# Layer-0 factor products: all eight built on the Vector engine in a three-slot rotation, with the GpSimd share and the extra slot in the edge ring removed

A Trainium2 kernel in raw Bass, reviewed for correctness before it was run.

## The reference

~~~python
import numpy as np
import jax
import jax.numpy as jnp
def _softmax(x, axis=-1):
    return jax.nn.softmax(x, axis=axis)
def _gelu(x):
    return jax.nn.gelu(x, approximate=True)
def _silu(x):
    return jax.nn.silu(x)
def _sigmoid(x):
    return jax.nn.sigmoid(x)
def _layernorm(x, axis=-1, eps=1e-05):
    m = jnp.mean(x, axis=axis, keepdims=True)
    v = jnp.var(x, axis=axis, keepdims=True)
    return (x - m) / jnp.sqrt(v + eps)
def _scatter_add(tgt, idx, src, axis=0):
    return tgt.at[idx].add(src)
def _segment_sum(src, seg, n):
    return jax.ops.segment_sum(src, seg, n)
kernel_name = 'mk_adj_resnorm_d2_adj_r2_edbdba'
def setup_inputs(seed: int=0):
    np.random.seed(seed)
    _w = jnp.asarray
    def _rec_inputs():
        import jax
        import jax.numpy as jnp
        _gk = jax.random.key(seed)
        x = -0.0005207 + 1.001 * jax.random.normal(jax.random.fold_in(_gk, 1), (8192, 128), jnp.float32)
        _a = jax.random.bernoulli(jax.random.fold_in(_gk, 2), 0.000488281, (8192, 8192))
        _a = jnp.logical_or(_a, jnp.swapaxes(_a, -1, -2))
        _a = jnp.logical_or(_a, jnp.eye(8192, dtype=bool))
        adj = _a.astype(jnp.int32)
        return (x, adj)
    x, adj = _rec_inputs()
    def _L0_gnn_setup():
        import jax, jax.numpy as jnp
        import numpy as np
        ALPHA = 0.2
        MASK_VAL = -9000000000000000.0
        key = jax.random.key(seed)
        k1, k2, k3, k4 = jax.random.split(key, 4)
        N, Fin, Fout = (4096, 128, 128)
        h = jax.random.normal(k1, (N, Fin), dtype=jnp.float32)
        adj = jax.random.randint(k2, (N, N), 0, 2, dtype=jnp.int32)
        W = jax.random.normal(k3, (Fin, Fout), dtype=jnp.float32) * 0.06
        a = jax.random.normal(k4, (2 * Fout, 1), dtype=jnp.float32) * 0.06
        return {'h': h, 'adj': adj, 'W': W, 'a': a}
    _L0_gnn_all = _L0_gnn_setup()
    _L0_gnn_in = {k: v for k, v in _L0_gnn_all.items() if k in ('W', 'a')}
    del _L0_gnn_all
    def _L1_gnn_setup():
        import jax, jax.numpy as jnp
        import numpy as np
        N = 8192
        F_IN = 128
        F_OUT = 128
        key = jax.random.key(seed)
        k1, k2, k3 = jax.random.split(key, 3)
        x = jax.random.normal(k1, (N, F_IN), dtype=jnp.float32)
        adj = jax.random.randint(k2, (N, N), 0, 2, dtype=jnp.int32)
        stdv = np.sqrt(6.0 / (2 * F_IN + F_OUT)).astype(np.float32)
        weight = jax.random.uniform(k3, (2 * F_IN, F_OUT), dtype=jnp.float32, minval=-stdv, maxval=stdv)
        bias = jnp.zeros((F_OUT,), dtype=jnp.float32)
        return {'x': x, 'adj': adj, 'weight': weight, 'bias': bias}
    _L1_gnn_all = _L1_gnn_setup()
    _L1_gnn_in = {k: v for k, v in _L1_gnn_all.items() if k in ('weight', 'bias')}
    del _L1_gnn_all
    return {'x': x, 'adj': adj, 'L0_gnn_W': _L0_gnn_in['W'], 'L0_gnn_a': _L0_gnn_in['a'], 'L1_gnn_weight': _L1_gnn_in['weight'], 'L1_gnn_bias': _L1_gnn_in['bias']}
def reference(x, adj, L0_gnn_W, L0_gnn_a, L1_gnn_weight, L1_gnn_bias):
    import jax
    import jax.numpy as jnp
    def _L0_gnn_ref(h, adj, W, a):
        import jax, jax.numpy as jnp
        import numpy as np
        ALPHA = 0.2
        MASK_VAL = -9000000000000000.0
        Fout = W.shape[1]
        Wh = h @ W
        a1, a2 = (a[:Fout, 0], a[Fout:, 0])
        e = (Wh @ a1)[:, None] + (Wh @ a2)[None, :]
        e = jnp.where(e > 0, e, ALPHA * e)
        e = jnp.where(adj > 0, e, MASK_VAL)
        attention = jax.nn.softmax(e, axis=1)
        h_prime = attention @ Wh
        return jax.nn.elu(h_prime)
    def _L1_gnn_ref(x, adj, weight, bias):
        import jax, jax.numpy as jnp
        import numpy as np
        N = 8192
        F_IN = 128
        F_OUT = 128
        a = adj.astype(x.dtype)
        deg = jnp.sum(a, axis=1, keepdims=True)
        x1 = a @ x / deg
        n_x = jnp.concatenate([x1, x], axis=1)
        return n_x @ weight + bias
    x = _layernorm(x + _L0_gnn_ref(x, adj, L0_gnn_W, L0_gnn_a), axis=-1)
    x = _layernorm(x + _L1_gnn_ref(x, adj, L1_gnn_weight, L1_gnn_bias), axis=-1)
    return x
_drawn_inputs = setup_inputs
def setup_inputs(seed=0):
    import zlib
    import numpy as np
    out = dict(_drawn_inputs(seed))
    spreads = {'L1_gnn_bias': (0.0, 0.1)}
    factors = {}
    for name, (base, spread) in spreads.items():
        noise = np.random.default_rng([zlib.crc32(name.encode()), seed]).standard_normal(out[name].shape)
        drawn = base * np.exp(spread * noise) if base else spread * noise
        out[name] = jnp.asarray(drawn.astype(out[name].dtype))
    for name, factor in factors.items():
        out[name] = (out[name] * factor).astype(out[name].dtype)
    return out
~~~

## The kernel before

This version passed the check below.

Parts that the change does not touch are left out, as marked.

~~~python
from contextlib import ExitStack
import concourse.bass as bass
from concourse import mybir
ALU = mybir.AluOpType
ACT = mybir.ActivationFunctionType
AX = mybir.AxisListType
F32 = mybir.dt.float32
BF16 = mybir.dt.bfloat16
F16 = mybir.dt.float16
F8 = mybir.dt.float8e4
U16 = mybir.dt.uint16
I32 = mybir.dt.int32
P = 128
BITS = 16
WPT = P // BITS
TPG = 2
GROUP = TPG * P
WPG = TPG * WPT
UNIT = 16
HALF = 8
MASK_SLOTS = 8
EDGE_SLOTS = 4
EDGES = 0x4040
BIG = 2.0 ** 88
X_SCALE = 2.0 ** 11
E_SCALE = 2.0 ** 14
F8_ONE = 2.0 ** -9
WIDEST = 10.0
MASKED = 9e15
ADJ_SLOTS = 2
RING_1 = 4
EPS = 1e-5
ALPHA = 0.2
def adj_resnorm_kernel(nc, x, adj, w0, a0, w1, b1, consts, out):
    N, F = x.shape
    NG = N // GROUP
    NJ = N // P
    UPG = NJ // UNIT
    FD = F + 1
    ROW = 2 * FD
    XB = 4
    NX = NJ // XB
    COLS = UNIT * P
    WPU = UNIT * WPG
    s_dram = nc.dram_tensor("s_and_t", [2 * NJ, P], F32, kind="Internal").ap()
    wh_dram = nc.dram_tensor("wh_rows", [N, F], F32, kind="Internal").ap()
    x1_dram = nc.dram_tensor("x1_rows", [N, F], F32, kind="Internal").ap()
    parts_dram = nc.dram_tensor("x1_parts", [N, ROW], F16, kind="Internal").ap()
    ctx = ExitStack()
    with ctx:
        def sb(name, shape, dt):
            return ctx.enter_context(nc.sbuf_tensor(name, shape, dt))
        def sem(name):
            return ctx.enter_context(nc.semaphore(name))
# ... lines 55 to 79 left out
        ident = consts_sb[:, 0:P]
        s_col, t_col, t_big, e_col, f_col, u_col, v_col, y_col, uy_col, vy_col, e_den, f_den = \
            (cols[:, k, :] for k in range(12))
        t_max, _, wh_max, wh_one, neg_t, neg_ft, inv_wh, scale_e, ones, sum_x = (one[:, k:k + 1] for k in range(10))
        t_max, t_spread = top_low[:, 2:3], wide_one[:, 7:8]
        half_max, row_max, neg_max, half_sum, row_sum = (wide_one[:, a:b] for a, b in ((0, 2), (2, 3), (3, 4), (4, 6), (6, 7)))
        minus_half, inv_den, flag, var_eps, rstd, minus_mean, shift = (one[:, k:k + 2] for k in range(10, 24, 2))
        nd = row_sums[:, :, 0:FD]
        hidden = row_sums[:, :, 0:F]
        scaled = row_sums[:, :, FD:FD + F]
        exp_in = part_sums[:, :, 0:F]
        wh = words[:, NG // 2:, :].rearrange("p g w -> p (g w)").bitcast(F32)[:, 0:NJ * F]\
            .rearrange("p (j f) -> p j f", f=F)
        early = words[:, 2:NG // 2, :].rearrange("p g w -> p (g w)").bitcast(F32)
        sizes, at, early_of = dict(product=3 * UNIT * F, wq=F + 2, w_turn=P, a_sb=2,
                                   s_turn=P, sum_xb=P), 0, {}
        for name, size in sizes.items():
            early_of[name] = early[:, at:at + size]
            at += size
        early_products = early_of["product"].rearrange("p (k j f) -> p k j f", k=3, f=F)
        late_product = edge_ring[:, 2:4, :, :].rearrange("p s j r -> p (s j r)").bitcast(F32)\
            .rearrange("p (j f) -> p j f", f=F)
        product = [early_products[:, k, :, :] if k < 3 else late_product for k in (0, 1, 2, 3, 0, 1, 2, 0)]
        x_in = factors[:, 1, :, :].rearrange("p j r -> p (j r)").bitcast(F32)[:, 0:NJ * F]\
            .rearrange("p (k j f) -> p k j f", k=NX, f=F)
        x_t = early_products[:, 2, 0:2 * XB, :].rearrange("p (k j) f -> p k (j f)", k=2)
        wq, w_turn, a_sb, s_turn, sum_xb = (early_of[n] for n in ("wq", "w_turn", "a_sb", "s_turn", "sum_xb"))
        ring_1 = adj_ring[:, :, :, :].rearrange("p s t c -> p (s t c)").bitcast(U16)[:, 0:RING_1 * UNIT * P]\
            .rearrange("p (s j r) -> p s j r", s=RING_1, j=UNIT)
        ring_1_bytes = ring_1.bitcast(F8)
        turned = level_ring[:, 0, :, :].rearrange("p j r -> p (j r)").bitcast(F32)[:, 0:2 * TPG * P]
        acc = [ctx.enter_context(nc.psum_tensor(f"acc{k}", [P, 512], F32)) for k in range(2 * TPG)]
        pack_ps = [ctx.enter_context(nc.psum_tensor(f"pack_ps{k}", [P, 512], F32)) for k in range(2)]
        turn_ps = [ctx.enter_context(nc.psum_tensor(f"turn_ps{k}", [P, 512], F32)) for k in range(2)]
        consts_in, w0_in, a0_in, w1_in, bias_in = (sem(n) for n in "consts_in w0_in a0_in w1_in bias_in".split())
        x_in_sem = [sem(f"x_in{k}") for k in range(NX // 2)]
        adj_in = [sem("adj_in0"), sem("adj_in1")]
        s_row_in = [sem("s_row_in0"), sem("s_row_in1")]
        rows_in, rows1_in = sem("rows_in"), sem("rows1_in")
        parts_in = [sem(f"parts_in{k}") for k in range(NJ // HALF)]
        s_out, x1_out, parts_out, y_out = (sem(n) for n in "s_out x1_out parts_out y_out".split())
        pack_w_ok, ones_ok, half_ok, tail_ok = (sem(n) for n in "pack_w_ok ones_ok half_ok tail_ok".split())
        w0_turned, w_turn_ok, wa_made, wa_ok = (sem(n) for n in "w0_turned w_turn_ok wa_made wa_ok".split())
        x_turned, x_t_ok, wh_made, wh_ok, top_ok = (sem(n) for n in "x_turned x_t_ok wh_made wh_ok top_ok".split())
        s_turned, s_turn_ok, sum_x_ok, sum_xb_ok = (sem(n) for n in "s_turned s_turn_ok sum_x_ok sum_xb_ok".split())
        mean_made, mean_ok, one_row_ok = (sem(n) for n in "mean_made mean_ok one_row_ok".split())
        t_top_ok, t_max_ok, wh_one_ok, wh_max_ok = (sem(n) for n in "t_top_ok t_max_ok wh_one_ok wh_max_ok".split())
        neg_ok, y_ok_col, uy_ok, exp_cols_ok, t_big_ok = (sem(n) for n in "neg_ok y_col_ok uy_ok exp_cols_ok t_big_ok".split())
        guard_ok, inv_ok, scale_ok, den_ok, den_hi_ok = (sem(n) for n in "guard_ok inv_ok scale_ok den_ok den_hi_ok".split())
        ef_ok, product_ok, product_dve_ok, high_ok, e_low_ok, f_low_ok = (
            sem(n) for n in "ef_ok product_ok product_dve_ok high_ok e_low_ok f_low_ok".split())
        packed, words_ok, unpacked = (sem(n) for n in "packed words_ok unpacked".split())
        score_ok, mask_ok, mask_used, acc_done, neg_ready = (sem(n) for n in "score_ok mask_ok mask_used acc_done neg_ready".split())
        slot_free, masks_there, sums_read = (sem(n) for n in "slot_free masks_there sums_read".split())
        pos_copied, neg_added, nd_ok, flag_ok, full_ok, inv_den_ok, hidden_ok, exp_in_ok, exp_ok, elu_ok = (
            sem(n) for n in "pos_copied neg_added nd_ok flag_ok full_ok inv_den_ok hidden_ok exp_in_ok exp_ok elu_ok".split())
        y_ok, stats_ok, mv_ok, var_ok, rstd_ok, minus_ok, shift_ok, x1_ok, high_part, low_part = (
            sem(n) for n in "y_ok stats_ok mv_ok var_ok rstd_ok minus_ok shift_ok x1_ok high_part low_part".split())
        fill_ok, relu_ok, scaled_ok = sem("fill_ok"), sem("relu_ok"), sem("scaled_ok")
        (low_ok, spread_ok, wide_ok, wh_saved, wh_out, w_t_in, w_wh_in, w_adj_in, w_x_in, w_stored, w_parts_in, w_step,
         w_max, w_exp, w_turned, w_copied, w_sum, w_hidden, w_elu_in, w_elu, w_y, w_stats, w_mv, w_var, w_rstd, w_x1, w_high,
         w_low, w_masks) = (sem(n) for n in (
            "low_ok spread_ok wide_ok wh_saved wh_out w_t_in w_wh_in w_adj_in w_x_in w_stored w_parts_in w_step "
            "w_max w_exp w_turned w_copied w_sum w_hidden w_elu_in w_elu w_y w_stats w_mv w_var w_rstd w_x1 w_high "
            "w_low w_masks").split())
        mask1_ok, mask1_used, acc1_done, copied1, nd1_ok, inv1_ok, mean1_ok, turned1, turned1_ok, proj1_ok, xb1_ok = (
            sem(n) for n in ("mask1_ok mask1_used acc1_done copied1 nd1_ok inv1_ok mean1_ok turned1 turned1_ok "
                             "proj1_ok xb1_ok").split())
        y1_ok, stats1_ok, mv1_ok, var1_ok, rstd1_ok, out_ok = (
            sem(n) for n in "y1_ok stats1_ok mv1_ok var1_ok rstd1_ok out_ok".split())
        x_tiles = x.rearrange("(j p) f -> p j f", p=P)
        adj_tiles = adj.rearrange("(g p t) c -> g p t c", g=NG, t=TPG)
# ... lines 152 to 168 left out
        HC = N // 2
# ... lines 170 to 178 left out
        def _(sp):
            def load_adj(g, c):
                sp.wait_ge(packed, UPG * g + c + 1)
                sp.dma_start(adj_ring[:, c % ADJ_SLOTS, :, :], adj_tiles[g, :, :, c * COLS:(c + 1) * COLS])\
                    .then_inc(adj_in[c % ADJ_SLOTS], 16)
# ... lines 184 to 198 left out
            for k in range(NX // 2):
                sp.dma_start(x_in[:, 2 * k:2 * k + 2].rearrange("p k j f -> p (k j) f"),
                             x_tiles[:, 2 * XB * k:2 * XB * (k + 1), :]).then_inc(x_in_sem[k], 16)
            load_adj(0, 0)
            load_adj(0, 1)
# ... lines 204 to 214 left out
            with sp.If(wide > 0):
                sp.dma_start(wh_dram.rearrange("(j p) f -> p j f", p=P), wh).then_inc(wh_out, 16)
                sp.wait_ge(wh_out, 16)
            sp.sem_inc(wh_saved, 1)
# ... lines 219 to 234 left out
            GPH = HALF // TPG
# ... lines 236 to 251 left out
            with sp.If(wide > 0):
                for k in range(NJ // HALF):
                    sp.wait_ge(parts_in[k], 16)
                sp.wait_ge(mask1_ok, UPG)
                sp.sem_inc(w_max, 1)
                sp.sem_inc(w_y, 1)
# ... lines 258 to 266 left out
                sp.wait_ge(w_stored, 32 * (NJ + 1))
                sp.dma_start(factors[:, 0, :, :], parts_tiles).then_inc(w_parts_in, 16)
            def rows_1(g):
                sp.dma_start(rows_x[:, :, :], x1_rows[g]).then_inc(rows1_in, 16)
# ... lines 271 to 274 left out
            with sp.Fori(1, NG) as g:
                sp.wait_ge(turned1, g)
                sp.wait_ge(xb1_ok, g)
                rows_1(g)
                store_1(g - 1)
            store_1(NG - 1)
            sp.wait_ge(y_out, 16 * NG)
        @block.gpsimd
        def _(pool):
            pool.memset(minus_half, -0.5).then_inc(half_ok, 1)
            pool.wait_ge(t_top_ok, 1)
            pool.wait_ge(low_ok, 2)
            pool.partition_all_reduce(top_low[:, 2:4], top_low[:, 0:2], P, bass.bass_isa.ReduceOp.max).then_inc(t_max_ok, 1)
            pool.wait_ge(wh_one_ok, 1)
            pool.partition_all_reduce(wh_max, wh_one, P, bass.bass_isa.ReduceOp.max).then_inc(wh_max_ok, 1)
            def make_product(n, slot_free=None):
                c, k = n // 2, n % 2
                js = slice(c * UNIT, (c + 1) * UNIT)
                if slot_free is not None:
                    pool.wait_ge(slot_free, 1)
                pool.tensor_tensor(product[n], wh[:, js, :],
                                   (e_col, f_col)[k][:, js].unsqueeze(2).to_broadcast([P, UNIT, F]), ALU.mult)\
                    .then_inc(product_ok, 1)
            pool.wait_ge(ef_ok, 2)
            make_product(2)
            make_product(3)
            make_product(4, e_low_ok)
            make_product(5, f_low_ok)
            def inverse_deviation(n, mv_sem, var_sem, rstd_sem):
                pool.wait_ge(half_ok, 1)
                pool.wait_ge(mv_sem, n)
                pool.tensor_scalar(var_eps, mv[:, :, 1], EPS, None, ALU.add).then_inc(var_sem, TPG)
                pool.wait_ge(var_sem, n)
                pool.tensor_tensor(rstd, var_eps, minus_half, ALU.pow).then_inc(rstd_sem, TPG)
            def softmax_rows(g):
                pool.wait_ge(half_ok, 1)
                pool.wait_ge(neg_added, TPG * (g + 1))
                pool.tensor_tensor(nd, nd, row_sums[:, :, FD:ROW], ALU.add).then_inc(nd_ok, 1)
                for b in range(TPG):
                    pool.wait_ge(mean_ok, 1)
                    pool.wait_ge(flag_ok, g + 1)
                    pool.tensor_scalar(part_sums[:, b, 0:FD], mean_row[:, :], flag[:, b:b + 1], None, ALU.mult)\
                        .then_inc(fill_ok, 1)
                pool.wait_ge(fill_ok, TPG * (g + 1))
                pool.tensor_tensor(nd, nd, part_sums[:, :, 0:FD], ALU.add).then_inc(full_ok, 1)
                for b in range(TPG):
                    pool.wait_ge(half_ok, 1)
# ... lines 322 to 325 left out
                pool.wait_ge(hidden_ok, TPG * (g + 1))
                pool.tensor_scalar(exp_in, hidden, 0.0, None, ALU.min).then_inc(exp_in_ok, 1)
                pool.wait_ge(half_ok, 1)
                pool.wait_ge(exp_in_ok, g + 1)
# ... lines 330 to 339 left out
            def scale_and_shift(g):
                inverse_deviation(TPG * (g + 1), mv_ok, var_ok, rstd_ok)
                pool.tensor_scalar(minus_mean, mv[:, :, 0], -1.0, None, ALU.mult).then_inc(minus_ok, TPG)
                pool.wait_ge(minus_ok, TPG * (g + 1))
                pool.wait_ge(rstd_ok, TPG * (g + 1))
                pool.tensor_tensor(shift, minus_mean, rstd, ALU.mult).then_inc(shift_ok, TPG)
            def low_parts(g):
                pool.wait_ge(half_ok, 1)
                pool.wait_ge(x1_ok, TPG * (g + 1))
                pool.tensor_scalar(scaled, rows_y[:, :, :], X_SCALE, None, ALU.mult).then_inc(scaled_ok, 1)
                pool.wait_ge(scaled_ok, g + 1)
                pool.wait_ge(high_part, g + 1)
                pool.tensor_tensor(parts[:, :, FD:FD + F], scaled, parts[:, :, 0:F], ALU.subtract).then_inc(low_part, 1)
            def output_0(g, first=False):
                softmax_rows(g)
# ... lines 355 to 368 left out
        def _(act):
            act.wait_ge(consts_in, 16)
            act.activation(pack_w[:, :], consts_sb[:, P:P + WPT], ACT.Copy).then_inc(pack_w_ok, 1)
            act.wait_ge(w0_turned, 1)
            act.activation(w_turn, turn_ps[0][:, 0:P], ACT.Copy).then_inc(w_turn_ok, 1)
            act.wait_ge(wa_made, 1)
            act.activation(wq[:, F:F + 2], turn_ps[1][:, 0:2], ACT.Copy).then_inc(wa_ok, 1)
            def copy_turned(k):
                act.wait_ge(x_turned, k + 1)
# ... lines 378 to 381 left out
            def copy_words(g, c):
                act.wait_ge(packed, UPG * g + c + 1 + ADJ_SLOTS)
                act.activation(words[:, g, c * WPU:(c + 1) * WPU], pack_ps[c % 2][:, 0:WPU], ACT.Copy)\
                    .then_inc(words_ok, 1)
# ... lines 386 to 388 left out
            act.wait_ge(s_turned, 1)
            act.activation(s_turn, turn_ps[0][:, 0:P], ACT.Copy).then_inc(s_turn_ok, 1)
            copy_words(0, 0)
            copy_words(0, 1)
            act.wait_ge(neg_ok, 2)
            act.activation(e_col, t_col, ACT.Exp, bias=neg_t).then_inc(exp_cols_ok, 1)
            act.activation(f_col, t_col, ACT.Exp, bias=neg_ft, scale=ALPHA).then_inc(exp_cols_ok, 1)
            act.wait_ge(t_big_ok, 1)
            def scores(g, slot, h, first=False):
# ... lines 398 to 415 left out
            def high_parts(g, first=False):
# ... lines 417 to 419 left out
                else:
                    act.wait_ge(parts_out, 16 * g)
                act.activation(parts[:, :, 0:F], rows_y[:, :, :], ACT.Copy, scale=X_SCALE).then_inc(high_part, 1)
            def next_words(g, c, last=False):
                if not (last and c >= 2):
# ... lines 425 to 432 left out
            def group(g, slot, loads, second=False, last=False):
                act.wait_ge(s_row_in[slot], 16 * loads)
                for h in range(8):
                    scores(g, slot, h)
                    if second and h == UPG + 1:
                        act.wait_ge(wh_saved, 1)
                        act.wait_ge(e_low_ok, UPG)
                        act.wait_ge(f_low_ok, UPG)
                    if h % 2:
                        next_words(g, h // 2, last)
                    if h == 2:
                        copy_positive(g - 1, second)
                    if h == 4:
                        exponential(g - 1)
                    if h == 6:
                        normalise(g - 1, second)
                    if h == 7:
                        high_parts(g - 1, second)
            for c in range(UPG):
                for k in range(2):
                    if c == 0 or c == UPG - 1:
                        act.wait_ge(product_dve_ok, (0 if c == 0 else 2) + k + 1)
                    else:
                        act.wait_ge(product_ok, 2 * (c - 1) + k + 1)
                    act.activation(factors[:, k, c * UNIT:(c + 1) * UNIT, 0:F], product[2 * c + k], ACT.Copy)\
                        .then_inc(high_ok, 1)
                if c == 0:
                    act.wait_ge(s_row_in[0], 16)
                for h in (2 * c, 2 * c + 1):
                    scores(0, 0, h, True)
                if c == 0:
                    act.wait_ge(uy_ok, 2)
                    act.activation(u_col, uy_col, ACT.Exp).then_inc(exp_cols_ok, 1)
                    act.activation(v_col, vy_col, ACT.Exp).then_inc(exp_cols_ok, 1)
                next_words(0, c)
            group(1, 1, 1, second=True)
            with act.Fori(1, NG // 2 - 1) as n:
                group(2 * n, 0, n + 1)
                group(2 * n + 1, 1, n + 1)
            group(NG - 2, 0, NG // 2)
# ... lines 473 to 477 left out
            with act.If(is_wide(act) > 0):
                with act.Fori(0, NJ) as i:
# ... lines 480 to 483 left out
                    for q in range(NX):
                        act.wait_ge(w_turned, NX * i + q + 1)
                        act.wait_ge(w_sum, NX * i + q + 1)
                        act.activation(prob_t[q % 2], turn_ps[q % 2][:, :], ACT.Copy).then_inc(w_copied, 1)
                    act.wait_ge(w_elu_in, i + 1)
                    act.activation(mean_row[:, 0:F], mean_row[:, 0:F], ACT.Exp).then_inc(w_elu, 1)
                    act.wait_ge(w_x1, i + 1)
                    act.activation(parts[:, 0, 0:F], rows_y[:, 0, :], ACT.Copy, scale=X_SCALE).then_inc(w_high, 1)
            def copy_sums(g, first=False):
                if first:
# ... lines 494 to 496 left out
                act.wait_ge(acc1_done, g + 1)
                act.activation(part_sums[:, 0, :], acc[0][:, 0:ROW], ACT.Copy).then_inc(copied1, 1)
                act.wait_ge(mask1_used, UPG * (g + 1) + RING_1)
                act.activation(part_sums[:, 1, :], acc[1][:, 0:ROW], ACT.Copy).then_inc(copied1, 1)
            def copy_turned_1(g, first=False):
                act.wait_ge(turned1, g + 1)
                if not first:
                    act.wait_ge(proj1_ok, g)
                act.activation(turned, turn_ps[0][:, :], ACT.Copy).then_inc(turned1_ok, 1)
            copy_sums(0, True)
            copy_turned_1(0, True)
# ... lines 508 to 511 left out
        def _(pe):
# ... lines 513 to 539 left out
            def packable(g, c, first=False):
                pe.wait_ge(adj_in[c % ADJ_SLOTS], 16 * (UPG // ADJ_SLOTS * g + c // ADJ_SLOTS + 1))
                if not first:
                    pe.wait_ge(words_ok, UPG * g + c - 1)
            def pack(c):
                for j in range(UNIT):
# ... lines 546 to 569 left out
            def multiply(g, h, factors_in=False, first=False):
                pe.wait_ge(mask_ok, 8 * g + h + 1)
                pe.sem_inc(masks_there, 1)
                for a in range(2 * TPG):
                    b, neg = a // 2, a % 2
                    if factors_in and a < 2:
                        pe.wait_ge((e_low_ok, f_low_ok)[neg], h // 2 + 1)
                    if h == 0 and not first:
                        pe.wait_ge(neg_added if neg else pos_copied, TPG * (g - 1) + b + 1)
                        pe.sem_inc(sums_read, 1)
                    for j in range(HALF):
# ... lines 581 to 601 left out
            with pe.If(is_wide(pe) > 0):
# ... lines 603 to 622 left out
                pe.wait_ge(w_parts_in, 16)
                pe.wait_ge(w_masks, UPG)
            def multiply_1(g, c, first=False):
                pe.wait_ge(mask1_ok, UPG * g + c + 1)
                pe.sem_inc(masks_there, 1)
                for b in range(TPG):
                    if c == 0 and first:
                        pe.wait_ge(neg_added if b else pos_copied, TPG * (NG - 1) + 1)
                    elif c == 0:
                        pe.wait_ge(copied1, TPG * (g - 1) + b + 1)
# ... lines 633 to 676 left out
        def _(dve):
            dve.memset(ones, 1.0).then_inc(ones_ok, 1)
            dve.memset(mean_row[:, F:FD], 1.0).then_inc(one_row_ok, 1)
            dve.memset(parts[:, :, F:FD], 1.0).then_inc(tail_ok, 1)
            dve.memset(parts[:, :, ROW - 1:ROW], 0.0).then_inc(tail_ok, 1)
            def copy_wh(k):
# ... lines 683 to 702 left out
            dve.wait_ge(low_ok, 1)
            dve.tensor_scalar(top_low[:, 1:2], top_low[:, 1:2], -1.0, None, ALU.mult).then_inc(low_ok, 1)
            dve.wait_ge(top_ok, NX)
            dve.tensor_reduce(wh_one, wh_top[:, :], AX.X, ALU.max).then_inc(wh_one_ok, 1)
            dve.tensor_scalar(t_big, t_col, -BIG, None, ALU.mult).then_inc(t_big_ok, 1)
            dve.wait_ge(x_t_ok, NX)
            dve.tensor_reduce(sum_x, x_sums[:, :], AX.X, ALU.add).then_inc(sum_x_ok, 1)
            dve.wait_ge(sum_x_ok, 1)
            dve.tensor_scalar(sum_xb, ident, 0.0, sum_x, ALU.mult, ALU.add).then_inc(sum_xb_ok, 1)
            dve.wait_ge(t_max_ok, 1)
            dve.tensor_scalar(neg_t, t_max, -1.0, None, ALU.mult).then_inc(neg_ok, 1)
            dve.tensor_scalar(neg_ft, t_max, -ALPHA, None, ALU.mult).then_inc(neg_ok, 1)
            dve.tensor_scalar(t_spread, t_max, top_low[:, 3:4], None, ALU.add).then_inc(spread_ok, 1)
            dve.wait_ge(spread_ok, 1)
            dve.tensor_scalar(wide_flag[:, :], t_spread, WIDEST, None, ALU.is_gt).then_inc(wide_ok, 1)
            dve.wait_ge(wh_max_ok, 1)
            dve.tensor_scalar(wh_one, wh_max, 1e-30, None, ALU.max).then_inc(guard_ok, 1)
            dve.wait_ge(guard_ok, 1)
            dve.reciprocal(inv_wh, wh_one).then_inc(inv_ok, 1)
            dve.wait_ge(inv_ok, 1)
            dve.tensor_scalar(scale_e, inv_wh, E_SCALE, None, ALU.mult).then_inc(scale_ok, 1)
            dve.wait_ge(exp_cols_ok, 2)
            dve.wait_ge(scale_ok, 1)
            for col, den in ((e_col, e_den), (f_col, f_den)):
                dve.tensor_scalar(den, col, E_SCALE, None, ALU.mult).then_inc(den_ok, 1)
                dve.tensor_scalar(col, col, scale_e, None, ALU.mult).then_inc(ef_ok, 1)
            def make_product(n):
                c, k = n // 2, n % 2
                js = slice(c * UNIT, (c + 1) * UNIT)
                dve.wait_ge(ef_ok, k + 1)
                dve.tensor_tensor(product[n], wh[:, js, :],
                                  (e_col, f_col)[k][:, js].unsqueeze(2).to_broadcast([P, UNIT, F]), ALU.mult)\
                    .then_inc(product_dve_ok, 1)
            make_product(0)
            make_product(1)
            dve.tensor_scalar(y_col, s_col, t_max, None, ALU.add).then_inc(y_ok_col, 1)
            dve.wait_ge(den_ok, 2)
            for k, den in enumerate((e_den, f_den)):
                dve.tensor_copy(factors[:, k, :, F], den).then_inc(den_hi_ok, 1)
            dve.wait_ge(y_ok_col, 1)
            dve.tensor_scalar(uy_col, y_col, 1.0 - ALPHA, 0.0, ALU.mult, ALU.min).then_inc(uy_ok, 1)
            dve.tensor_scalar(vy_col, y_col, ALPHA - 1.0, 0.0, ALU.mult, ALU.min).then_inc(uy_ok, 1)
            dve.wait_ge(den_hi_ok, 2)
            for k, den in enumerate((e_den, f_den)):
                dve.tensor_tensor(factors[:, k, :, ROW - 1], den, factors[:, k, :, F], ALU.subtract)\
                    .then_inc(den_hi_ok, 1)
            def unpack(g, c, ring, slot, bits=range(BITS // 2)):
                src = words[:, g, c * WPU:(c + 1) * WPU].rearrange("p (j w) -> p j w", j=UNIT)
                dst = ring[:, slot, :, :]
                for k in bits:
                    to = dst[:, :, k * WPG:(k + 1) * WPG]
                    if k < 7:
                        d = dve.tensor_scalar(to, src, 6 - k, EDGES, ALU.logical_shift_left, ALU.bitwise_and)
                    else:
                        d = dve.tensor_scalar(to, src, k - 6, EDGES, ALU.logical_shift_right, ALU.bitwise_and)
                return d
            def masks(g, c, output=None, second=False):
                dve.wait_ge(mask_used, 8 * g + 2 * c + 2)
                dve.wait_ge(words_ok, UPG * g + c + 1)
                if output == "sums":
                    add_negative(g - 1, second)
                unpack(g, c, edge_ring, c % EDGE_SLOTS, range(0, 6))
                if output == "sums":
                    find_empty(g - 1)
                unpack(g, c, edge_ring, c % EDGE_SLOTS, range(6, 8)).then_inc(unpacked, 1)
                negative(g, c, 0)
                if output == "sums":
# ... lines 770 to 777 left out
            def negative(g, c, k):
                dve.wait_ge(unpacked, UPG * g + c + 1)
                dve.wait_ge(score_ok, 8 * g + 2 * c + k + 1)
                level = level_ring[:, (2 * c + k) % MASK_SLOTS, :, :]
                dve.tensor_tensor(level, level, edge_ring[:, c % EDGE_SLOTS, k * HALF:(k + 1) * HALF, :],
                                  ALU.bitwise_and).then_inc(neg_ready, 1)
            def positive(g, c, k):
                dve.wait_ge(neg_ready, 8 * g + 2 * c + k + 1)
                edges = edge_ring[:, c % EDGE_SLOTS, k * HALF:(k + 1) * HALF, :]
                dve.tensor_tensor(edges, edges, level_ring[:, (2 * c + k) % MASK_SLOTS, :, :], ALU.bitwise_xor)\
                    .then_inc(mask_ok, 1)
            def low_of(n, done):
                c, k = n // 2, n % 2
                js = slice(c * UNIT, (c + 1) * UNIT)
                dve.wait_ge(high_ok, n + 1)
                dve.tensor_tensor(factors[:, k, js, FD:FD + F], product[n], factors[:, k, js, 0:F], ALU.subtract)\
                    .then_inc(done, 1)
            def add_negative(g, first=False):
                if not first:
                    dve.wait_ge(low_part, g)
                for b in range(TPG):
                    dve.wait_ge(pos_copied, TPG * g + b + 1)
                    if b == 0:
                        dve.wait_ge(acc_done, 3 * g + 2)
                    else:
                        dve.wait_ge(mask_used, 8 * (g + 1) + MASK_SLOTS)
                    dve.scalar_tensor_tensor(out=row_sums[:, b, :], in0=acc[2 * b + 1][:, 0:ROW],
                                             scalar=v_col[:, bass.ds(TPG * g + b, 1)], in1=part_sums[:, b, :],
                                             op0=ALU.mult, op1=ALU.add).then_inc(neg_added, 1)
            def find_empty(g):
                dve.wait_ge(nd_ok, g + 1)
                dve.tensor_scalar(flag, row_sums[:, :, F], 0.0, None, ALU.is_equal).then_inc(flag_ok, 1)
            def invert_sum(g):
                dve.wait_ge(full_ok, g + 1)
                dve.reciprocal(inv_den, row_sums[:, :, F]).then_inc(inv_den_ok, 1)
            def statistics(g, stats_sem, rows_ok=None):
                dve.wait_ge(y_ok if rows_ok is None else rows_ok, g + 1)
                for b in range(TPG):
                    d = dve.bn_stats(stats[:, b, :], rows_y[:, b, :])
# ... lines 817 to 820 left out
                for b in range(TPG):
                    dve.bn_aggr(mv[:, b, :], stats[:, b, :]).then_inc(mv_sem, 1)
            def normalise(g, rstd_sem, done):
                dve.wait_ge(rstd_sem, TPG * (g + 1))
                for b in range(TPG):
                    dve.tensor_scalar(rows_y[:, b, :], rows_y[:, b, :], mv[:, b, 0:1], rstd[:, b:b + 1],
                                      ALU.subtract, ALU.mult).then_inc(done, 1)
            def group(g, second=False):
                masks(g, 0)
                masks(g, 1, "sums", second)
                masks(g, 2, "statistics")
                masks(g, 3)
            for c in range(UPG):
                low_of(2 * c, e_low_ok)
                low_of(2 * c + 1, f_low_ok)
                if c == 2:
                    dve.wait_ge(e_low_ok, 3)
                    make_product(6)
                    make_product(7)
                masks(0, c)
            dve.wait_ge(mean_made, 1)
            dve.tensor_scalar(mean_row[:, 0:F], turn_ps[1][:, 0:F], 1.0 / N, inv_wh, ALU.mult, ALU.mult)\
                .then_inc(mean_ok, 1)
            dve.wait_ge(exp_cols_ok, 4)
            dve.wait_ge(mean_ok, 1)
            dve.wait_ge(one_row_ok, 1)
            group(1, second=True)
            with dve.Fori(2, NG - 1) as g:
                group(g)
            group(NG - 1)
            def masks_1(g, c):
                dve.wait_ge(mask1_used, UPG * g + c + 1)
                unpack(g, c, ring_1, c).then_inc(mask1_ok, 1)
            def means_1(g, first=False):
                dve.wait_ge(copied1, TPG * (g + 1))
                if not first:
                    dve.wait_ge(turned1, g)
                dve.tensor_tensor(nd, part_sums[:, :, 0:FD], part_sums[:, :, FD:ROW], ALU.add).then_inc(nd1_ok, 1)
                dve.wait_ge(nd1_ok, g + 1)
                dve.reciprocal(inv_den, row_sums[:, :, F]).then_inc(inv1_ok, 1)
# ... lines 861 to 878 left out
            def finish_layer_0():
                add_negative(NG - 1)
                dve.wait_ge(neg_added, TPG * NG)
                dve.tensor_tensor(nd, nd, row_sums[:, :, FD:ROW], ALU.add).then_inc(nd_ok, 1)
                find_empty(NG - 1)
                dve.wait_ge(flag_ok, NG)
# ... lines 885 to 893 left out
                dve.wait_ge(hidden_ok, TPG * NG)
                dve.tensor_scalar(exp_in, hidden, 0.0, None, ALU.min).then_inc(exp_in_ok, 1)
                dve.wait_ge(exp_ok, NG)
                dve.scalar_tensor_tensor(out=hidden, in0=hidden, scalar=0.0, in1=exp_in, op0=ALU.max, op1=ALU.add)\
# ... lines 898 to 906 left out
                dve.scalar_tensor_tensor(out=parts[:, :, FD:FD + F], in0=rows_y[:, :, :], scalar=X_SCALE,
                                         in1=parts[:, :, 0:F], op0=ALU.mult, op1=ALU.subtract).then_inc(low_part, 1)
            for c in range(UPG):
                masks_1(0, c)
            finish_layer_0()
            def wide_tile(i):
                steps = [0]
                STEPS = 18
# ... lines 915 to 929 left out
                then(dve.tensor_reduce(row_max, half_max, AX.X, ALU.max))
                dve.tensor_scalar(neg_max, row_max, -1.0, None, ALU.mult).then_inc(w_max, 1)
                dve.wait_ge(w_exp, 2 * i + 2)
                then(dve.tensor_reduce(row_sum, half_sum, AX.X, ALU.add))
                then(dve.reciprocal(row_sum, row_sum))
                dve.wait_ge(w_sum, NX * (i + 1) + 2)
                dve.tensor_scalar(hidden[:, 0, :], acc[0][:, 0:F], row_sum, None, ALU.mult).then_inc(w_hidden, 1)
                dve.wait_ge(w_hidden, i + 2)
                dve.tensor_scalar(mean_row[:, 0:F], hidden[:, 0, :], 0.0, None, ALU.min).then_inc(w_elu_in, 1)
                dve.wait_ge(w_elu, i + 1)
                then(dve.scalar_tensor_tensor(out=hidden[:, 0, :], in0=hidden[:, 0, :], scalar=0.0,
# ... lines 941 to 951 left out
                dve.tensor_scalar(rows_y[:, 0, :], rows_y[:, 0, :], mv[:, 0, 0:1], rstd[:, 0:1],
                                  ALU.subtract, ALU.mult).then_inc(w_x1, 1)
                dve.wait_ge(w_x1, i + 1)
                dve.wait_ge(w_high, i + 1)
                dve.scalar_tensor_tensor(out=parts[:, 0, FD:FD + F], in0=rows_y[:, 0, :], scalar=X_SCALE,
                                         in1=parts[:, 0, 0:F], op0=ALU.mult, op1=ALU.subtract).then_inc(w_low, 1)
                assert steps[0] == STEPS
            with dve.If(is_wide(dve) > 0):
# ... lines 960 to 980 left out
def kernel(x, adj, L0_gnn_W, L0_gnn_a, L1_gnn_weight, L1_gnn_bias):
# ... lines 982 to 991 left out
    for name, a in (("x", x), ("adj", adj), ("w0", L0_gnn_W), ("a0", L0_gnn_a), ("w1", L1_gnn_weight),
# ... lines 993 to 995 left out
        args.append(nc.dram_tensor(f"in_{name}", a.shape, _mybir.dt.from_np(a.dtype), kind="ExternalInput").ap())
    args.append(nc.dram_tensor("out_0", x.shape, _mybir.dt.float32, kind="ExternalOutput").ap())
# ... lines 998 to 1001 left out
~~~

## The change

The eight fp32 products of Wh with the exponential columns e and f are now all made by the Vector engine, instead of being split between it and GpSimd. They rotate through the three product slots in the early part of `words`, indexed by `n % 3`, so the fourth slot borrowed from `edge_ring` is no longer needed. Each pass of the first group finishes the low halves of one pair of products and then makes the next pair, ahead of its masks. One semaphore, `product_ok`, tells ScalarE when each product is ready to be rounded into `factors`.

~~~diff
--- before.py
+++ after.py
@@ -95,15 +95,12 @@
                                    s_turn=P, sum_xb=P), 0, {}
         for name, size in sizes.items():
             early_of[name] = early[:, at:at + size]
             at += size
-        early_products = early_of["product"].rearrange("p (k j f) -> p k j f", k=3, f=F)
-        late_product = edge_ring[:, 2:4, :, :].rearrange("p s j r -> p (s j r)").bitcast(F32)\
-            .rearrange("p (j f) -> p j f", f=F)
-        product = [early_products[:, k, :, :] if k < 3 else late_product for k in (0, 1, 2, 3, 0, 1, 2, 0)]
+        product = early_of["product"].rearrange("p (k j f) -> p k j f", k=3, f=F)
         x_in = factors[:, 1, :, :].rearrange("p j r -> p (j r)").bitcast(F32)[:, 0:NJ * F]\
             .rearrange("p (k j f) -> p k j f", k=NX, f=F)
-        x_t = early_products[:, 2, 0:2 * XB, :].rearrange("p (k j) f -> p k (j f)", k=2)
+        x_t = product[:, 2, 0:2 * XB, :].rearrange("p (k j) f -> p k (j f)", k=2)
         wq, w_turn, a_sb, s_turn, sum_xb = (early_of[n] for n in ("wq", "w_turn", "a_sb", "s_turn", "sum_xb"))
         ring_1 = adj_ring[:, :, :, :].rearrange("p s t c -> p (s t c)").bitcast(U16)[:, 0:RING_1 * UNIT * P]\
             .rearrange("p (s j r) -> p s j r", s=RING_1, j=UNIT)
         ring_1_bytes = ring_1.bitcast(F8)
@@ -125,10 +122,10 @@
         mean_made, mean_ok, one_row_ok = (sem(n) for n in "mean_made mean_ok one_row_ok".split())
         t_top_ok, t_max_ok, wh_one_ok, wh_max_ok = (sem(n) for n in "t_top_ok t_max_ok wh_one_ok wh_max_ok".split())
         neg_ok, y_ok_col, uy_ok, exp_cols_ok, t_big_ok = (sem(n) for n in "neg_ok y_col_ok uy_ok exp_cols_ok t_big_ok".split())
         guard_ok, inv_ok, scale_ok, den_ok, den_hi_ok = (sem(n) for n in "guard_ok inv_ok scale_ok den_ok den_hi_ok".split())
-        ef_ok, product_ok, product_dve_ok, high_ok, e_low_ok, f_low_ok = (
-            sem(n) for n in "ef_ok product_ok product_dve_ok high_ok e_low_ok f_low_ok".split())
+        ef_ok, product_ok, high_ok, e_low_ok, f_low_ok = (
+            sem(n) for n in "ef_ok product_ok high_ok e_low_ok f_low_ok".split())
         packed, words_ok, unpacked = (sem(n) for n in "packed words_ok unpacked".split())
         score_ok, mask_ok, mask_used, acc_done, neg_ready = (sem(n) for n in "score_ok mask_ok mask_used acc_done neg_ready".split())
         slot_free, masks_there, sums_read = (sem(n) for n in "slot_free masks_there sums_read".split())
         pos_copied, neg_added, nd_ok, flag_ok, full_ok, inv_den_ok, hidden_ok, exp_in_ok, exp_ok, elu_ok = (
@@ -286,21 +283,8 @@
             pool.wait_ge(low_ok, 2)
             pool.partition_all_reduce(top_low[:, 2:4], top_low[:, 0:2], P, bass.bass_isa.ReduceOp.max).then_inc(t_max_ok, 1)
             pool.wait_ge(wh_one_ok, 1)
             pool.partition_all_reduce(wh_max, wh_one, P, bass.bass_isa.ReduceOp.max).then_inc(wh_max_ok, 1)
-            def make_product(n, slot_free=None):
-                c, k = n // 2, n % 2
-                js = slice(c * UNIT, (c + 1) * UNIT)
-                if slot_free is not None:
-                    pool.wait_ge(slot_free, 1)
-                pool.tensor_tensor(product[n], wh[:, js, :],
-                                   (e_col, f_col)[k][:, js].unsqueeze(2).to_broadcast([P, UNIT, F]), ALU.mult)\
-                    .then_inc(product_ok, 1)
-            pool.wait_ge(ef_ok, 2)
-            make_product(2)
-            make_product(3)
-            make_product(4, e_low_ok)
-            make_product(5, f_low_ok)
             def inverse_deviation(n, mv_sem, var_sem, rstd_sem):
                 pool.wait_ge(half_ok, 1)
                 pool.wait_ge(mv_sem, n)
                 pool.tensor_scalar(var_eps, mv[:, :, 1], EPS, None, ALU.add).then_inc(var_sem, TPG)
@@ -449,13 +433,11 @@
                     if h == 7:
                         high_parts(g - 1, second)
             for c in range(UPG):
                 for k in range(2):
-                    if c == 0 or c == UPG - 1:
-                        act.wait_ge(product_dve_ok, (0 if c == 0 else 2) + k + 1)
-                    else:
-                        act.wait_ge(product_ok, 2 * (c - 1) + k + 1)
-                    act.activation(factors[:, k, c * UNIT:(c + 1) * UNIT, 0:F], product[2 * c + k], ACT.Copy)\
+                    act.wait_ge(product_ok, 2 * c + k + 1)
+                    act.activation(factors[:, k, c * UNIT:(c + 1) * UNIT, 0:F], product[:, (2 * c + k) % 3, :, :],
+                                   ACT.Copy)\
                         .then_inc(high_ok, 1)
                 if c == 0:
                     act.wait_ge(s_row_in[0], 16)
                 for h in (2 * c, 2 * c + 1):
@@ -729,11 +711,11 @@
             def make_product(n):
                 c, k = n // 2, n % 2
                 js = slice(c * UNIT, (c + 1) * UNIT)
                 dve.wait_ge(ef_ok, k + 1)
-                dve.tensor_tensor(product[n], wh[:, js, :],
+                dve.tensor_tensor(product[:, n % 3, :, :], wh[:, js, :],
                                   (e_col, f_col)[k][:, js].unsqueeze(2).to_broadcast([P, UNIT, F]), ALU.mult)\
-                    .then_inc(product_dve_ok, 1)
+                    .then_inc(product_ok, 1)
             make_product(0)
             make_product(1)
             dve.tensor_scalar(y_col, s_col, t_max, None, ALU.add).then_inc(y_ok_col, 1)
             dve.wait_ge(den_ok, 2)
@@ -789,9 +771,10 @@
             def low_of(n, done):
                 c, k = n // 2, n % 2
                 js = slice(c * UNIT, (c + 1) * UNIT)
                 dve.wait_ge(high_ok, n + 1)
-                dve.tensor_tensor(factors[:, k, js, FD:FD + F], product[n], factors[:, k, js, 0:F], ALU.subtract)\
+                dve.tensor_tensor(factors[:, k, js, FD:FD + F], product[:, n % 3, :, :], factors[:, k, js, 0:F],
+                                  ALU.subtract)\
                     .then_inc(done, 1)
             def add_negative(g, first=False):
                 if not first:
                     dve.wait_ge(low_part, g)
@@ -832,12 +815,11 @@
                 masks(g, 3)
             for c in range(UPG):
                 low_of(2 * c, e_low_ok)
                 low_of(2 * c + 1, f_low_ok)
-                if c == 2:
-                    dve.wait_ge(e_low_ok, 3)
-                    make_product(6)
-                    make_product(7)
+                if c < UPG - 1:
+                    make_product(2 * c + 2)
+                    make_product(2 * c + 3)
                 masks(0, c)
             dve.wait_ge(mean_made, 1)
             dve.tensor_scalar(mean_row[:, 0:F], turn_ps[1][:, 0:F], 1.0 / N, inv_wh, ALU.mult, ALU.mult)\
                 .then_inc(mean_ok, 1)
~~~

## The check

The check is the build for the chip, then a run in the instruction-level simulator with its race detector on. The run must end, and the outputs must be finite and agree with the reference within bounds. The ways it can end:

A. it passes
B. a data race: two accesses to the same memory (SBUF, PSUM or DRAM) that nothing orders, a PSUM bank conflict among them
C. a semaphore race: a wait that different increments can meet, or an increment or clear that is not ordered with a wait and can change what the wait sees
D. deadlock or hang: instructions wait on each other for ever, whether the build finds the cycle, the simulator stops, or the run times out
E. NaN or inf turns up in an output or on the way
F. wrong values: finite, but they differ from the reference by more than the check allows
G. a read of memory that was never written or still holds another tile's data, or an access out of bounds
H. the build refuses the kernel: no space, an operand or instruction that the hardware rules do not allow, or a check of the builder such as low-precision accumulation
I. the chip stops the program with an error

## The review, before the run

**Slot reuse.** Products 0 to 7 fall in slots 0,1,2,0,1,2,0,1. A slot has two readers: ScalarE's `ACT.Copy` into `factors[..., 0:F]`, and the Vector engine's `low_of`.
- Pass c=0 runs `low_of(0)` and `low_of(1)`, which wait for `high_ok` 1 and 2. It then makes products 2 (slot 2) and 3 (slot 0). Slot 0 held product 0, whose ScalarE read is covered by `high_ok >= 1`.
- Pass c=1 waits for `high_ok` 3 and 4, then makes 4 (slot 1, was 1) and 5 (slot 2, was 2). Both reads are covered.
- Pass c=2 waits for `high_ok` 5 and 6, then makes 6 (slot 0, was 3) and 7 (slot 1, was 4). Both are covered.

No slot is overwritten before its `low_of` has been issued.

**Same-engine write after read.** The old `dve.wait_ge(e_low_ok, 3)` is gone, and only queue order separates `low_of(0)` reading slot 0 from `make_product(3)` writing it. The Vector queue is strictly FIFO. The passing version already has this pattern back to back: `dve.tensor_scalar(den, col, E_SCALE, ...)` reads `col`, and the next instruction `dve.tensor_scalar(col, col, scale_e, ...)` overwrites it with no wait. The checker accepted that. This is still the place that deserves the least trust.

**Same-engine read after write.**
- `low_of(n)` reads a product that the Vector engine wrote. The order runs product → `product_ok` → ScalarE copy → `high_ok` → `dve.wait_ge(high_ok, n + 1)`.
- `make_product` reads columns and `wh` made earlier on its own engine. `dve.wait_ge(ef_ok, k + 1)` follows the column write, which is later in the queue than all of `copy_wh`.

**Slot 2 and `x_t`.** `x_t` still lies in slot 2 and PE reads it for Wh. The first product written there is number 2. GpSimd's old write was ordered after PE's reads through `ef_ok`, an increment by the Vector engine, so the Vector engine already had that order itself.

**Counts.** `product_ok` gets 2 increments before the loop and 2 in each of passes 0 to 2, which makes 8. ScalarE waits for `2 * c + k + 1`, from 1 to 8. One engine makes all increments in index order, so no other increment can meet a wait.

**Deadlock.** The new edges run from the Vector engine's pass c−1 to ScalarE's pass c.
- ScalarE pass 1 needs products 2 and 3, made after `low_of(0)` and `low_of(1)`, which need only `high_ok` 2 from pass 0.
- ScalarE pass 2 needs products 4 and 5. These follow `masks(0, 0)` (scores 1 and 2, `words_ok` 1, `mask_used` 2) and `high_ok` 4 from pass 1.
- ScalarE pass 3 needs products 6 and 7, after `masks(0, 1)`, as before.
- The thresholds `8 * g + 2 * c + 2` for group 0 are 2 to 8, which the eight starting credits for the mask slots meet.
- The next pair is made before each `masks(0, c)`, so ScalarE is never held for the masks of the preceding pass. No cycle appears.

**Overwriting the early area.** Group 1 on ScalarE still waits for `e_low_ok` and `f_low_ok` to reach `UPG` before the copies that follow its h = 5 scores. Those waits cover `low_of(6)` and `low_of(7)`, and every `make_product` precedes them in Vector queue order.

**What GpSimd loses.** Its waits for `ef_ok`, `e_low_ok` and `f_low_ok` go. Its next work waits for `neg_added`, `mean_ok` and `flag_ok`, which come later from the Vector engine.

**Edge ring.** Slots 2 and 3 lose a user; `unpack` writes them before any read.

**Shapes and space.** `product[:, n % 3, :, :]` is [P, 16, 128] fp32, and `wh[:, js, :]` matches. The early area holds 14 × 512 = 7168 words per partition and 6660 are used. The broadcast `tensor_tensor` already ran on this engine.

**Numerics.** The fp32 products and the high/low split are the same; only the engine differs.

Left-out lines could still name a removed view or semaphore, but nothing shown does.

A 92%, B 3%, C 1%, D 2%, E 0.3%, F 0.7%, G 0.3%, H 0.6%, I 0.1%.

Forecast: A.

## The result

The version failed with a data race.

~~~text
RaceCondition: Single-core race (core 0)
WRITE(words) without proper synchronization with prior op READ(words) which is DVE instruction #112, but this WRITE is only synchronized with DVE instructions through #107.
Prior Instruction I-3929 : DVE TensorTensor wait:S[high_ok]>=1 out=[dt.float16@factors_set+129:[[33024, 128], [258, 16], [1, 128]]] in=[dt.float32@words_set+1024:[[16384, 128], [1, 2048]], dt.float16@factors_set:[[33024, 128], [258, 16], [1, 128]]] op=AluOpType.subtract  update:S[e_low_ok]++1
Current Instruction I-3935 : DVE TensorTensor wait:S[ef_ok]>=2 out=[dt.float32@words_set+1024:[[16384, 128], [1, 2048]]] in=[dt.float32@words_set+10240:[[16384, 128], [1, 2048]], dt.float32@cols_set+272:[[768, 128], [1, 16], [0, 128]]] op=AluOpType.mult  update:S[product_ok]++1
~~~

## The repair

A later version passed the same check. Against the failing version:

~~~diff
--- before.py
+++ after.py
@@ -705,19 +705,22 @@
             dve.tensor_scalar(scale_e, inv_wh, E_SCALE, None, ALU.mult).then_inc(scale_ok, 1)
             dve.wait_ge(exp_cols_ok, 2)
             dve.wait_ge(scale_ok, 1)
             for col, den in ((e_col, e_den), (f_col, f_den)):
                 dve.tensor_scalar(den, col, E_SCALE, None, ALU.mult).then_inc(den_ok, 1)
                 dve.tensor_scalar(col, col, scale_e, None, ALU.mult).then_inc(ef_ok, 1)
             def make_product(n):
                 c, k = n // 2, n % 2
                 js = slice(c * UNIT, (c + 1) * UNIT)
-                dve.wait_ge(ef_ok, k + 1)
+                if n < 3:
+                    dve.wait_ge(ef_ok, k + 1)
+                else:
+                    dve.wait_ge((e_low_ok, f_low_ok)[(n - 3) % 2], (n - 3) // 2 + 1)
                 dve.tensor_tensor(product[:, n % 3, :, :], wh[:, js, :],
                                   (e_col, f_col)[k][:, js].unsqueeze(2).to_broadcast([P, UNIT, F]), ALU.mult)\
                     .then_inc(product_ok, 1)
             make_product(0)
             make_product(1)
             dve.tensor_scalar(y_col, s_col, t_max, None, ALU.add).then_inc(y_ok_col, 1)
             dve.wait_ge(den_ok, 2)
             for k, den in enumerate((e_den, f_den)):
                 dve.tensor_copy(factors[:, k, :, F], den).then_inc(den_hi_ok, 1)
~~~

## Why

**The fault.** With `n % 3`, `make_product(n)` for n >= 3 overwrites a slot that `low_of(n - 3)` reads. Both run on the Vector engine. The only wait in the new `make_product` is `dve.wait_ge(ef_ok, k + 1)`, which concerns the columns and says nothing about that read.

**Reading the message.** The current instruction reads `words` at 10240. `wh` starts at 8192, since `x` gives `NG = 32` and 16 groups of 512 words precede it, so this is c = 1. It also reads `cols` at 272, which is `f_col` (4 × 64) plus 16, so k = 1. That makes it `make_product(3)`, writing slot 0 at offset 1024. The prior instruction waits for `high_ok` >= 1, reads slot 0 and increments `e_low_ok`. That is `low_of(0)`.

**Why "through #107".** Taking `low_of(0)` as #112 and counting back over the printed lines:
- the two `den_hi_ok` subtractions are #110 and #111
- `vy_col` and `uy_col` are #109 and #108
- the two `tensor_copy` instructions into `factors` are #107 and #106

The last wait of the Vector engine on one of its own recent increments is `dve.wait_ge(den_hi_ok, 2)`, which covers exactly #107. The later waits reach no further. `high_ok` 1 and 2 come from ScalarE copies that waited only for products 0 and 1, and `ef_ok` is older still. So at `make_product(3)` nothing shows that #112 has finished. The checker does not accept queue order as that proof here.

**Other trips.** By the code, products 5 and 7 have the same gap, against `low_of(2)` and `low_of(4)` of their own pass. Products 4 and 6 follow a `masks(0, c)`, where `dve.wait_ge(unpacked, ...)` waits for a Vector instruction later than the read concerned. The run stopped at the first report, so these are counted and not run.

**What the change removed.** The earlier version put `dve.wait_ge(e_low_ok, 3)` before `make_product(6)` and `make_product(7)`. There product 7 took slot 0, last read by `low_of(4)`, and the third `e_low_ok` increment is `low_of(4)`'s own. The change deleted that wait and brought more rewrites of the same kind.

**The repair.** For n >= 3, `dve.wait_ge((e_low_ok, f_low_ok)[(n - 3) % 2], (n - 3) // 2 + 1)` waits for:
- n = 3: `e_low_ok` 1, from `low_of(0)`
- n = 4: `f_low_ok` 1, from `low_of(1)`
- n = 5: `e_low_ok` 2, from `low_of(2)`
- n = 6: `f_low_ok` 2, from `low_of(3)`
- n = 7: `e_low_ok` 3, from `low_of(4)`

Each is the exact last Vector reader of the slot, and all lie earlier in the queue, so no cycle arises. This adds real completion order. By the count above, the waits for n = 4 and 6 are probably redundant, but no run tested that. The `if n < 3` branch keeps the old `ef_ok` wait. Dropping it for later products is harmless, because `make_product(1)` already waited for `ef_ok` >= 2 on the same queue.

**Not settled.** In the passing version, `dve.tensor_scalar(den, col, ...)` is followed at once by a rewrite of `col` with no wait, and the checker let it through. That rewrite also reads `col` in place, which may be the difference, but nothing printed shows the checker's rule.

## On a chip

Probably only the checker objects. The Trainium skill's "VectorE: DVE Perf Modes" measured a hazard between consecutive Vector instructions that one intervening Vector instruction removed, and here `low_of(1)` and `make_product(2)` stand between the read and the overwrite. That measurement is for reads after writes, so a write after a read is not directly covered.

## The review in hindsight

The review found the exact pair, "only queue order separates `low_of(0)` reading slot 0 from `make_product(3)` writing it", and called it the place that deserves the least trust. It nevertheless settled the question with "The Vector queue is strictly FIFO" and "The checker accepted that", and gave B 3%.

Two things were assumed. One was that issue order counts as completion order. The slot section shows it: "No slot is overwritten before its `low_of` has been issued" speaks of issue, and "covered" there meant only ScalarE's read. The other was that one accepted pair, whose rewrite reads `col` in place, speaks for an overwrite that does not read its old contents.

A closer precedent stood in the diff. The deleted `dve.wait_ge(e_low_ok, 3)` was the Vector engine waiting for its own `low_of(4)` before `make_product(7)` rewrote slot 0, with `low_of(5)` and `make_product(6)` in between. That is the same spacing as `low_of(0)` and `make_product(3)`. Asking which wait reaches `low_of(0)`'s increment before product 3 would have found none.

The counts, the deadlock trace and the ScalarE reuse argument stand.

## What to carry to other kernels

When a change moves a buffer's producer onto the engine that also reads the buffer, check reuse for each slot as completion of every reader, those on the same engine included: name the semaphore, the count and the increment. Queue order on one engine did not satisfy the race detector here, even with two instructions in between. When a diff deletes an engine's wait on its own semaphore, work out which read or write that wait covered before calling it redundant. One unguarded pair that passed is no proof that another pair of different form will pass.
